# A change to a kernel

A Trainium2 kernel in Tile for eight cores. Each change is traced through the code before it is run; then its result is given, and at the end why.

## The inputs

From the reference program:

~~~python
kernel_name = 'mk_perceiver_d1_seqx_r8_3b9205'
~~~

The reference program's inputs, by name, type and shape, before any split over the cores:

~~~text
x: bfloat16 [32, 64, 512]
ctx_4096: bfloat16 [32, 128, 512]
L0_xattn_Wq_d: bfloat16 [512, 64]
L0_xattn_W_qk: bfloat16 [64, 512]
L0_xattn_Wkv_d: bfloat16 [512, 32]
L0_xattn_Wv_u: bfloat16 [32, 512]
L0_attn_Wqkv: bfloat16 [512, 384]
L0_attn_bqkv: bfloat16 [384]
L0_attn_Wo: bfloat16 [128, 512]
L0_attn_bo: bfloat16 [512]
L0_ffn_weight: bfloat16 [512, 512]
L0_ffn_hadamard: bfloat16 [512, 512]
~~~

## The kernel

This version passes the check below.

~~~python
import math
from concourse import bass, mybir
from concourse.libnrt import PhysicalAddress, logical_to_physical_core_id
from concourse.replica_groups import get_dma_mask_from_physical
F32 = mybir.dt.float32
BF16 = mybir.dt.bfloat16
ALU = mybir.AluOpType
ACT = mybir.ActivationFunctionType
AX = mybir.AxisListType
ENG = mybir.EngineType
N_CORES = 8
T = 2
NB = 4
E = 512
EC = 4
H = 16
LKV = 32
LQ = 64
D = 128
MAGIC = 192.0
BIG = 1.0e30
QC = 3 * D // N_CORES
RW = E // N_CORES
WM = QC + RW
COL = 0.48
LAT = 200.0
SAME = 130.0
WINDOW = 250.0
SWITCH = 108.0
FIRST = 800.0
FILL = 0.6
BANKS = 7
TICK = 3413.0
COLUMNS = 3300
SHIFT = {}
def input_shard_spec():
    ax = ("core_a", "core_b", "hbm")
    return {
        "x": (ax, None, None),
        "ctx_4096": (ax, None, None),
        "L0_attn_Wqkv": (None, ax),
        "L0_ffn_weight": (ax, None),
        "L0_ffn_hadamard": (None, ax),
    }
class Plan:
    def __init__(self):
        self.ops = []
        self.writers = {}
        self.bonus = 0.0
    def op(self, engs, fn, reads=(), writes=(), alloc=None, lat=None, bonus=0.0, mode="f"):
        alloc = alloc or {}
        deps = set()
        for n in list(reads) + list(writes):
            deps.update(self.writers.get(n, ()))
        k = len(self.ops)
        for n in reads:
            assert n in self.writers, n
        for n in writes:
            self.writers.setdefault(n, []).append(k)
        names = [n for n in list(reads) + list(writes) if n.startswith("P:")]
        self.ops.append(
            dict(k=k, engs=engs, fn=fn, deps=deps, alloc=alloc, lat=lat, bonus=bonus + self.bonus + SHIFT.get(k, 0.0), ps=set(names), writes=writes, mode=mode)
        )
    def schedule(self):
        ops = self.ops
        tail = [0.0] * len(ops)
        succ = [[] for _ in ops]
        for o in ops:
            for d in o["deps"]:
                succ[d].append(o["k"])
        for o in reversed(ops):
            own = min(o["engs"].values())
            tail[o["k"]] = own + max(((o["lat"] or LAT) + tail[s] for s in succ[o["k"]]), default=0.0)
        users = {}
        for o in ops:
            for n in o["ps"]:
                users[n] = users.get(n, 0) + 1
        free = {}
        end = {}
        on = {}
        mode = "f"
        bank_free = [0.0] * BANKS
        bank_of = {}
        ps_end = {}
        left = set(range(len(ops)))
        sched = []
        while left:
            cands = []
            for k in left:
                o = ops[k]
                if any(d in left for d in o["deps"]):
                    continue
                bank = 0.0
                if o["alloc"]:
                    av = sorted(b for b in bank_free if b is not None)
                    if len(av) < len(o["alloc"]):
                        continue
                    bank = av[len(o["alloc"]) - 1]
                opts = []
                for e, d in o["engs"].items():
                    ready = max(
                        (end[q] + (ops[q]["lat"] or (LAT if on[q] != e or e == "P" else SAME)) for q in o["deps"]),
                        default=0.0,
                    )
                    s0 = max(ready, bank, free.get(e, 0.0))
                    if e == "P" and o["mode"] != mode:
                        d += SWITCH
                    opts.append((s0 + d, s0, e))
                fin, s0, e = min(opts)
                cands.append((s0, -(tail[k] + o["bonus"]), k, e, fin))
            assert cands, "no bank for any operation"
            first = min(cands)
            near = [c for c in cands if c[3] == first[3] and c[0] <= first[0] + WINDOW]
            best = min(near, key=lambda c: (c[1], c[2]))
            best = (None, best[2], best[3], best[0], best[4])
            _, k, eng, start, fin = best
            o = ops[k]
            left.discard(k)
            free[eng] = fin
            if eng == "P":
                mode = o["mode"]
            end[k] = fin
            on[k] = eng
            for n in o["alloc"]:
                b = min((v, i) for i, v in enumerate(bank_free) if v is not None)[1]
                bank_free[b] = None
                bank_of[n] = b
            for n in o["ps"]:
                users[n] -= 1
                ps_end[n] = max(ps_end.get(n, 0.0), fin)
                if not users[n]:
                    bank_free[bank_of[n]] = ps_end[n] + LAT
            sched.append((start, len(sched), k, eng))
        sched.sort()
        return sched, bank_of, end
    def order(self):
        ops = self.ops
        sched, bank_of, end = self.schedule()
        fill = {}
        pe = [(start, k) for start, _, k, eng in sched if eng == "P"]
        load = []
        for a, (start, k) in enumerate(pe):
            m = ops[k]["mode"]
            load.append((start, end[k], {"s": 512, "t": 288, "v": 528}.get(m, (end[k] - start) / COL)))
            if not a:
                continue
            t, before = end[pe[a - 1][1]], ops[pe[a - 1][1]]["mode"]
            gap = start - t - (0.0 if before == m == "f" else 2 * SWITCH)
            n = int(gap * FILL / (64 * COL))
            if n >= 2:
                fill[k] = 64 * n
                load.append((t, start, 64 * n))
        w = pe[0][0]
        while w < pe[-1][0]:
            def count():
                return sum(c * max(0.0, min(b, w + TICK) - max(a, w)) / (b - a) for a, b, c in load)
            room = [
                (ops[k]["mode"] != "f" or ops[pe[a - 1][1]]["mode"] != "f", end[pe[a - 1][1]] - start, k, start)
                for a, (start, k) in enumerate(pe)
                if a and w + 0.3 * TICK <= start < w + TICK
            ]
            for _, _, k, start in sorted(room):
                need = COLUMNS - count()
                if need <= 0:
                    break
                n = min(256, 64 * int(need / 64 + 1))
                fill[k] = fill.get(k, 0) + n
                load.append((start, start + n * COL, n))
            w += TICK / 2
        out = []
        for start, _, k, eng in sched:
            if k in fill:
                out.append((None, eng, fill[k]))
            out.append((ops[k], eng, start))
        return out, bank_of
def kernel(tc, ins, outs):
    nc = tc.nc
    out = outs[0]
    V, S, G, P = nc.vector, nc.scalar, nc.gpsimd, nc.tensor
    with (
        tc.tile_pool(name="sb", bufs=1) as cp,
        tc.tile_pool(name="ps", bufs=1, space=bass.MemoryType.PSUM) as pp,
    ):
        def ct(shape, dt, name):
            return cp.tile(shape, dt, name=name, tag=name)
        parts = [(0, 0, E), (1, 0, E // 2), (1, E // 2, E)]
        rec = [ct([128, N_CORES, b - a], BF16, f"rec{k}") for k, (_, a, b) in enumerate(parts)]
        pl = Plan()
        R = {}
        vars_ = {}
        def copy(eng, dst, src):
            if eng == "A":
                S.activation(out=dst, in_=src, func=ACT.Copy)
            else:
                V.tensor_copy(out=dst, in_=src)
        def both(n):
            return {"A": 55 + n / 1.2, "D": 65 + n / 0.96}
        def both16(n):
            return {"A": 55 + n / 1.2, "D": 65 + n / 1.92}
        def transposed(name, src, dst, n, reads, writes, evac=copy):
            k = n // len(writes)
            for h, w in enumerate(writes):
                pn = f"P:{name}{h}"
                def tr(eng, h=h, pn=pn):
                    for c in range(k):
                        P.transpose(R[pn][:, c, :], src[:, (h * k + c) * 128 : (h * k + c + 1) * 128], ident[:])
                pl.op(
                    {"P": k * 128 * COL}, tr, (reads if len(writes) == 1 else [reads[min(h, len(reads) - 1)]]) + ["ident"],
                    [pn], alloc={pn: ([128, k, 128], BF16)},
                )
                pl.op(
                    both16(k * 128), lambda eng, h=h, pn=pn: evac(eng, dst[:, h * k : h * k + k], R[pn][:]), [pn], [w]
                )
        def stats(name, src, reads):
            st = ct([128, len(src), 6], F32, name + "st")
            mv = ct([128, 2], F32, name + "mv")
            ve = vars_[name] = ct([128, 1], F32, name + "ve")
            r = ct([128, 1], F32, name + "r")
            for k, (s, rd) in enumerate(zip(src, reads)):
                pl.op(
                    {"D": 70 + E / len(src) / 0.96}, lambda eng, k=k, s=s: V.bn_stats(out=st[:, k, :], in_=s),
                    [rd], [f"{name}st{k}"],
                )
            def aggr(eng):
                V.bn_aggr(out=mv[:], in_=st[:])
                V.tensor_scalar(out=ve[:], in0=mv[:, 1:2], scalar1=1e-5, scalar2=None, op0=ALU.add)
            pl.op(
                {"D": 270}, aggr,
                [f"{name}st{k}" for k in range(len(src))], [name + "mv", name + "ve"],
            )
            def power(eng):
                G.tensor_tensor(out=r[:], in0=ve[:], in1=half[:], op=ALU.pow)
            pl.op(
                {"G": 510}, power,
                [name + "mv", "half"], [name + "r"],
            )
            return r
        def load(name, shape, src, q, dt=BF16, dst=None, lat=2000.0, reads=()):
            t = dst if dst is not None else ct(shape, dt, name)
            eng = {"SP": nc.sync, "A": S, "G": G}[q]
            pl.op({q: 390.0}, lambda _: eng.dma_start(out=t if dst is not None else t[:], in_=src), reads, [name], lat=lat, bonus=4e6 - 1e4 * len(pl.ops))
            return t
        def chunks(ap):
            return ap[:, :].rearrange("(c p) n -> p c n", p=128)
        xs = ins["x"][:, :, :].rearrange("b s e -> (b s) e").rearrange("(t p) e -> p t e", p=128)
        x = ct([128, T, E], BF16, "x")
        ctx = ct([128, NB, E], BF16, "ctx")
        def ctx_src(b):
            return ins["ctx_4096"][b, :, :]
        load("x0", None, xs[:, 0, :], "SP", dst=x[:, 0, :])
        wq = load("wq", [128, EC, LQ], chunks(ins["L0_xattn_Wq_d"]), "A")
        load("ctx0", None, ctx_src(0), "SP", dst=ctx[:, 0, :])
        load("ctx1", None, ctx_src(1), "SP", dst=ctx[:, 1, :])
        wkv = load("wkv", [128, EC, LKV], chunks(ins["L0_xattn_Wkv_d"]), "SP")
        load("x1", None, xs[:, 1, :], "SP", dst=x[:, 1, :])
        wqk = ct([128, H * LKV], BF16, "wqk")
        wvu = ct([128, E], BF16, "wvu")
        def pads(eng):
            V.memset(wqk[:], 0.0)
            V.memset(wvu[:], 0.0)
        pl.op({"D": 550}, pads, (), ["wqkz", "wvuz"], bonus=5e5)
        load("wqk", None, ins["L0_xattn_W_qk"][:, :], "SP", dst=wqk[0:LQ, :], reads=["wqkz"])
        load("ctx2", None, ctx_src(2), "SP", dst=ctx[:, 2, :])
        load("ctx3", None, ctx_src(3), "SP", dst=ctx[:, 3, :])
        load("wvu", None, ins["L0_xattn_Wv_u"][:, :], "SP", dst=wvu[0:LKV, :], reads=["wvuz"])
        wm = ct([128, EC, WM], BF16, "wm")
        load("wqkv", None, chunks(ins["L0_attn_Wqkv"]), "SP", dst=wm[:, :, 0:QC])
        load("had", None, chunks(ins["L0_ffn_hadamard"]), "SP", dst=wm[:, :, QC:WM])
        fw = load("fw", [RW, E], ins["L0_ffn_weight"][:, :], "SP")
        bqb = load("bqb", [128, 3 * D], ins["L0_attn_bqkv"][:].partition_broadcast(128), "SP")
        wo = load("wo", [128, E], ins["L0_attn_Wo"][:, :], "SP")
        bob = load("bob", [128, E], ins["L0_attn_bo"][:].partition_broadcast(128), "SP")
        ident = ct([128, 128], BF16, "ident")
        avg = ct([128, 128], BF16, "avg")
        half = ct([128, 1], F32, "half")
        magc = ct([128, 1], F32, "magc")
        ma = ct([128, 128], BF16, "ma")
        mb = ct([128, 128], BF16, "mb")
        sel4 = ct([128, 4], F32, "sel4")
        sel = ct([128, 4, 128], BF16, "sel")
        nm = [[ct([128, 128], BF16, f"nm{t}{g}") for g in range(2)] for t in range(T)]
        cqt = [ct([128, 128], BF16, f"cqt{t}") for t in range(T)]
        vt = [ct([128, H, LKV + 1], BF16, f"v{b}") for b in range(NB)]
        dummy = ct([128, 1], F32, "dummy")
        def consts_a(eng):
            G.memset(ident[:], 1.0)
            G.affine_select(
                out=ident[:], in_=ident[:], compare_op=ALU.is_equal, fill=0.0, base=0,
                pattern=[[-1, 128]], channel_multiplier=1,
            )
        def consts_b(eng):
            V.memset(avg[:], 1.0 / E)
            V.memset(half[:], -0.5)
            V.memset(magc[:], MAGIC)
        def consts_c(eng):
            V.memset(ma[:], 0.0)
            V.memset(mb[:], 0.0)
            V.memset(ma[0:1, 0:64], 1.0)
            V.memset(ma[32:33, 64:128], 1.0)
            V.memset(mb[0:1, 64:128], -BIG)
            V.memset(mb[32:33, 0:64], -BIG)
        def consts_z(eng):
            for t in range(T):
                for g in range(2):
                    G.memset(nm[t][g][:], 0.0)
                G.memset(cqt[t][:], 0.0)
        def consts_s(eng):
            V.tensor_reduce(
                out=sel4[:], in_=ident[:].rearrange("p (i j) -> p j i", j=32)[:, 0:4, :],
                axis=AX.X, op=ALU.add,
            )
            V.tensor_copy(out=sel[:], in_=sel4[:].unsqueeze(2).to_broadcast([128, 4, 128]))
        def consts_v(eng):
            for b in range(NB):
                G.memset(vt[b][:, :, LKV : LKV + 1], 1.0)
        def warm_act(eng):
            S.activation(out=dummy[:], in_=magc[:], func=ACT.Exp, scale=-1.0)
        pl.op({"D": 250}, consts_b, (), ["avg", "magc", "half"], bonus=1e6)
        pl.op({"G": 500}, consts_a, (), ["ident"], bonus=1e6)
        pl.op({"A": 1500}, warm_act, ["magc"], ["dummy"], bonus=2e6)
        junk = ct([128, E], BF16, "junk")
        spun = pp.tile([128, E], F32, name="spun", tag="spun")
        def spin(n):
            while n > 0:
                m = min(n, E)
                P.matmul(spun[:, 0:m], lhsT=junk[:, 0:128], rhs=junk[:, 0:m], start=True, stop=True)
                n -= m
        def warm_pe(eng):
            spin(4 * E + E // 2)
        pl.op({"D": 270}, lambda eng: V.memset(junk[:], 0.0), (), ["junk"], bonus=2e6)
        pl.op({"P": 1920}, warm_pe, ["junk"], ["spun"], bonus=2e6)
        pl.op({"D": 700}, consts_c, (), ["ma", "mb"], bonus=9e5)
        pl.op({"G": 600}, consts_z, (), ["nm0", "nm1", "zq0", "zq1"], bonus=9e5)
        pl.op({"D": 700}, consts_s, ["ident"], ["sel"], bonus=8e5)
        pl.op({"G": 500}, consts_v, (), [f"one{b}" for b in range(NB)], bonus=5e5)
        wkv4 = ct([128, EC, 4, LKV], BF16, "wkv4")
        pl.op(
            {"D": 200},
            lambda eng: V.tensor_copy(
                out=wkv4[:], in_=wkv[:].unsqueeze(2).to_broadcast([128, EC, 4, LKV])
            ),
            ["wkv"], ["wkv4"],
        )
        def colmean(name, w, n):
            pn = "P:m" + name
            def mm(eng):
                for c in range(EC):
                    P.matmul(R[pn][:], lhsT=avg[:], rhs=w[:, c, :], start=c == 0, stop=c == EC - 1)
            pl.op({"P": EC * n * COL}, mm, [name, "avg"], [pn], alloc={pn: ([128, n], F32)})
            return pn
        wqc = ct([128, EC, LQ], BF16, "wqc")
        pm = colmean("wq", wq, LQ)
        pl.op(
            {"D": 350},
            lambda eng: V.tensor_tensor(
                out=wqc[:], in0=wq[:], in1=R[pm][:].unsqueeze(1).to_broadcast([128, EC, LQ]), op=ALU.subtract
            ),
            ["wq", pm], ["wqc"],
        )
        mine_m = ct([128, EC, WM], BF16, "mine_m")
        every_m = ct([128, N_CORES, EC, WM], BF16, "every_m")
        mine_t = ct([128, EC, RW], BF16, "mine_t")
        every_t = ct([128, N_CORES, EC, RW], BF16, "every_t")
        def exchange(k, every, mine, reads, write):
            def send(eng):
                cc.remote_dma_broadcast_einops(
                    every[:].rearrange("p r c n -> p r (c n)"), mine[:].rearrange("p c n -> p (c n)"),
                    remote_sem=cc.sems[k], repeat="R p f -> S p R f",
                )
            def wait(eng):
                cc.wait_inc(cc.sems[k], 16, acquire=[every[:]])
            pl.op({"G": 300}, send, reads, [write + "s"], lat=4500)
            pl.op({"G": 100}, wait, [write + "s"], [write])
        def shared_weights():
            pn = "P:wm"
            mean = ct([128, WM], BF16, "wmean")
            def mm(eng):
                for c in range(EC):
                    P.matmul(R[pn][:], lhsT=avg[:], rhs=wm[:, c, :], start=c == 0, stop=c == EC - 1)
            pl.op({"P": EC * WM * COL}, mm, ["wqkv", "had", "avg"], [pn], alloc={pn: ([128, WM], F32)})
            pl.op(both(WM), lambda eng: copy(eng, mean[:], R[pn][:]), [pn], ["wmean"])
            pl.op(
                {"G": EC * WM * 1.95},
                lambda eng: G.tensor_tensor(
                    out=mine_m[:], in0=wm[:], in1=mean[:].unsqueeze(1).to_broadcast([128, EC, WM]), op=ALU.subtract
                ),
                ["wqkv", "had", "wmean"], ["mine_m"],
            )
            exchange(0, every_m, mine_m, ["mine_m"], "every_m")
            asum = ct([RW, 1], F32, "asum")
            sw = ct([RW, 1], F32, "sw")
            th = ct([RW, 2], F32, "th")
            t1 = ct([RW, E], BF16, "t1")
            t2 = ct([RW, E], BF16, "t2")
            tq = ct([RW, E], BF16, "tq")
            pl.op(
                {"A": 640},
                lambda eng: S.activation(out=t1[:], in_=fw[:], func=ACT.Abs, accum_out=asum[:]),
                ["fw"], ["asum"],
            )
            def small(eng):
                G.tensor_scalar(out=sw[:], in0=asum[:], scalar1=1.0 / E, scalar2=1e-5, op0=ALU.mult, op1=ALU.max)
                G.tensor_scalar(out=th[:, 0:1], in0=sw[:], scalar1=0.5, scalar2=None, op0=ALU.mult)
                G.tensor_scalar(out=th[:, 1:2], in0=sw[:], scalar1=-0.5, scalar2=None, op0=ALU.mult)
            pl.op({"G": 600}, small, ["asum"], ["th"])
            for k, (tt, cmp) in enumerate(((t1, ALU.is_gt), (t2, ALU.is_lt))):
                pl.op(
                    {"G": 2000},
                    lambda eng, k=k, tt=tt, cmp=cmp: G.tensor_scalar(
                        out=tt[:], in0=fw[:], scalar1=th[:, k : k + 1], scalar2=sw[:], op0=cmp, op1=ALU.mult
                    ),
                    ["fw", "th"], [f"t{k}"],
                )
            pl.op(
                {"G": 1100},
                lambda eng: G.tensor_tensor(out=tq[:], in0=t1[:], in1=t2[:], op=ALU.subtract), ["t0", "t1"], ["tq"],
            )
            pt = "P:tq"
            def tr(eng):
                for c in range(EC):
                    P.transpose(R[pt][:, c, :], tq[:, c * 128 : (c + 1) * 128], ident[0:RW, 0:RW])
            pl.op({"P": 4 * 70}, tr, ["tq", "ident"], [pt], alloc={pt: ([128, EC, RW], BF16)})
            pl.op(both16(256), lambda eng: copy(eng, mine_t[:], R[pt][:]), [pt], ["mine_t"])
            exchange(1, every_t, mine_t, ["mine_t"], "every_t")
        ckt = [ct([128, 2, 128], BF16, f"ckt{t}") for t in range(T)]
        def keys(t):
            cT = ct([128, EC, 2, 128], BF16, f"cT{t}")
            for bb in range(2):
                b = 2 * t + bb
                transposed(f"ctxT{b}", ctx[:, b, :], cT[:, :, bb, :], EC, [f"ctx{b}"], [f"cT{t}"])
            pn = f"P:k{t}"
            def mm(eng):
                for c in range(EC):
                    P.matmul(
                        R[pn][:], lhsT=wkv4[:, c, :, :].rearrange("p a b -> p (a b)"), rhs=cT[:, c, :, :],
                        start=c == 0, stop=c == EC - 1,
                    )
            pl.op({"P": EC * 256 * COL}, mm, [f"cT{t}", "wkv4"], [pn], alloc={pn: ([128, 2, 128], F32)})
            pl.op(both(256), lambda eng: copy(eng, ckt[t][:], R[pn][:]), [pn], [f"ckt{t}"])
        def values(t):
            for bb in range(2):
                b = 2 * t + bb
                pn = f"P:v{b}"
                pl.op(
                    {"P": 512 * COL},
                    lambda eng, bb=bb, pn=pn: P.matmul(
                        R[pn][:], lhsT=ckt[t][:, bb, :], rhs=wvu[:], start=True, stop=True
                    ),
                    [f"ckt{t}", "wvu"], [pn], alloc={pn: ([128, H, LKV], F32)},
                )
                pl.op(
                    both(512), lambda eng, b=b, pn=pn: copy(eng, vt[b][:, :, 0:LKV], R[pn][:]),
                    [pn, f"one{b}"], [f"vt{b}"],
                )
        cws = [ct([128, 4, 128], BF16, f"cw{t}") for t in range(T)]
        def queries(t):
            xt = ct([128, EC, 128], BF16, f"xt{t}")
            transposed(f"xT{t}", x[:, t, :], xt[:], EC, [f"x{t}"], [f"xt{t}", f"xu{t}"])
            r = stats(f"a{t}", [x[:, t, :]], [f"x{t}"])
            pq, pt, pw = f"P:q{t}", f"P:qt{t}", f"P:w{t}"
            cq = ct([128, LQ], BF16, f"cq{t}")
            def mm(eng):
                for c in range(EC):
                    P.matmul(R[pq][:], lhsT=xt[:, c, :], rhs=wqc[:, c, :], start=c == 0, stop=c == EC - 1)
            pl.op({"P": EC * 40}, mm, [f"xt{t}", f"xu{t}", "wqc"], [pq], alloc={pq: ([128, LQ], F32)})
            pl.op(
                {"D": 200},
                lambda eng: V.tensor_scalar(
                    out=cq[:], in0=R[pq][:], scalar1=r[:], scalar2=1.0 / math.sqrt(LKV), op0=ALU.mult, op1=ALU.mult
                ),
                [pq, f"a{t}r"], [f"cq{t}"],
            )
            pl.op(
                {"P": 60}, lambda eng: P.transpose(R[pt][:], cq[:], ident[:]),
                [f"cq{t}", "ident"], [pt], alloc={pt: ([LQ, 128], BF16)},
            )
            pl.op(
                both16(128), lambda eng: copy(eng, cqt[t][0:LQ, :], R[pt][:]), [pt, f"zq{t}"], [f"cqt{t}"]
            )
            for h in range(2):
                ph = f"{pw}{h}"
                def mm2(eng, h=h, ph=ph):
                    for j in range(2):
                        q = 2 * h + j
                        P.matmul(
                            R[ph][:, j, :], lhsT=wqk[:, q * 128 : (q + 1) * 128], rhs=cqt[t][:], start=True, stop=True
                        )
                pl.op({"P": 256 * COL}, mm2, [f"cqt{t}", "wqk"], [ph], alloc={ph: ([128, 2, 128], F32)})
                pl.op(
                    both(256), lambda eng, h=h, ph=ph: copy(eng, cws[t][:, 2 * h : 2 * h + 2, :], R[ph][:]),
                    [ph], [f"cw{t}"],
                )
        x1 = [ct([128, E], BF16, f"xx1{t}") for t in range(T)]
        tmps = [[ct([128, 8, LKV], BF16, f"tmp{t}{g}") for g in range(2)] for t in range(T)]
        def cross_attention(t):
            cw = cws[t]
            nt = ct([128, 128], BF16, f"nt{t}")
            pts = [ct([128, 4, 128], BF16, f"pt{t}{i}") for i in range(4)]
            sn = [f"P:s{t}{i}" for i in range(4)]
            def scores(eng, pair):
                for j in range(4):
                    for bb in range(2):
                        for i in pair:
                            rows = slice(32 * i, 32 * i + 32)
                            P.matmul(
                                R[sn[i]][64 * bb : 64 * bb + 64, j, :],
                                lhsT=cw[rows, j, 64 * bb : 64 * bb + 64], rhs=ckt[t][rows, bb, :],
                                start=True, stop=True,
                            )
            for pair in ((0, 1), (2, 3)):
                pl.op(
                    {"P": 330}, lambda eng, pair=pair: scores(eng, pair), [f"cw{t}", f"ckt{t}"],
                    [sn[i] for i in pair], alloc={sn[i]: ([128, 4, 128], F32) for i in pair}, mode="s",
                )
                for i in pair:
                    pl.op(
                        {"D": 610},
                        lambda eng, i=i: V.tensor_reduce(
                            out=nm[t][i // 2][:, 32 * i : 32 * i + 4], in_=R[sn[i]][:], axis=AX.X, op=ALU.max, negate=True
                        ),
                        [sn[i], f"nm{t}"], [f"nm{t}{i}"],
                    )
                half = slice(32 * pair[0], 32 * pair[0] + 64)
                pn = f"P:n{t}{pair[0]}"
                pl.op(
                    {"P": 60},
                    lambda eng, g=pair[0] // 2, pn=pn: P.transpose(R[pn][:], nm[t][g][:], ident[:]),
                    [f"nm{t}{i}" for i in pair] + ["ident"], [pn], alloc={pn: ([128, 128], BF16)},
                )
                pl.op(
                    both16(128), lambda eng, half=half, pn=pn: copy(eng, nt[half, :], R[pn][half, :]),
                    [pn], [f"nt{t}{pair[0]}"],
                )
                tn = [f"P:t{t}{i}" for i in range(4)]
                def shifted(eng, pair=pair, tn=tn):
                    for bb in range(2):
                        for i in pair:
                            rows = slice(32 * i, 32 * i + 32)
                            P.matmul(
                                R[tn[i]][:, :, 64 * bb : 64 * bb + 64], lhsT=ckt[t][rows, bb, :],
                                rhs=cw[rows, :, 64 * bb : 64 * bb + 64],
                                start=bb == 0, stop=False, skip_group_check=True,
                            )
                    for j in range(4):
                        for i in pair:
                            P.matmul(
                                R[tn[i]][:, j, :], lhsT=sel[32 * i : 32 * i + 4, j, :],
                                rhs=nt[32 * i : 32 * i + 4, :],
                                start=False, stop=j == 3, skip_group_check=True,
                            )
                pl.op(
                    {"P": 630}, shifted, [f"cw{t}", f"ckt{t}", f"nt{t}{pair[0]}", "sel"],
                    [tn[i] for i in pair], alloc={tn[i]: ([128, 4, 128], F32) for i in pair}, mode="t",
                )
                for i in pair:
                    pl.op(
                        {"A": 490},
                        lambda eng, i=i, tn=tn: S.activation(out=pts[i][:], in_=R[tn[i]][:], func=ACT.Exp),
                        [tn[i]], [f"pt{t}{i}"],
                    )
            on = [f"P:o{t}{g}" for g in range(2)]
            for g in range(2):
                def pv(eng, g=g):
                    for j in (2 * g, 2 * g + 1):
                        for i in range(4):
                            for bb in range(2):
                                h = 4 * j + i
                                P.matmul(
                                    R[on[g]][64 * bb : 64 * bb + 64, h - 8 * g, :],
                                    lhsT=pts[i][:, j, 64 * bb : 64 * bb + 64], rhs=vt[2 * t + bb][:, h, :],
                                    start=True, stop=True,
                                )
                pl.op(
                    {"P": 350}, pv, [f"pt{t}{i}" for i in range(4)] + [f"vt{2 * t}", f"vt{2 * t + 1}"],
                    [on[g]], alloc={on[g]: ([128, 8, LKV + 1], F32)}, mode="v",
                )
                rs = ct([128, 8], F32, f"rs{t}{g}")
                tmp = tmps[t][g]
                cols = slice(256 * g, 256 * g + 256)
                pl.op(
                    {"D": 140}, lambda eng, g=g, rs=rs: V.reciprocal(out=rs[:], in_=R[on[g]][:, :, LKV]),
                    [on[g]], [f"rs{t}{g}"],
                )
                pl.op(
                    {"D": 340},
                    lambda eng, g=g, rs=rs, tmp=tmp: V.tensor_tensor(
                        out=tmp[:], in0=R[on[g]][:, :, 0:LKV],
                        in1=rs[:].unsqueeze(2).to_broadcast([128, 8, LKV]), op=ALU.mult,
                    ),
                    [on[g], f"rs{t}{g}"], [f"tmp{t}{g}"],
                )
                pl.op(
                    {"D": 200, "G": 620},
                    lambda eng, tmp=tmp, cols=cols: (G if eng == "G" else V).tensor_tensor(
                        out=x1[t][:, cols], in0=tmp[:].rearrange("p a b -> p (a b)"), in1=x[:, t, cols], op=ALU.add
                    ),
                    [f"tmp{t}{g}", f"x{t}"], [f"X1{t}{g}"],
                )
        x2 = [ct([128, E], BF16, f"xx2{t}") for t in range(T)]
        x2t = [ct([128, EC, 128], BF16, f"x2t{t}") for t in range(T)]
        def attention(t):
            X1 = [f"X1{t}0", f"X1{t}1"]
            xt = ct([128, EC, 128], BF16, f"x1t{t}")
            for g in range(2):
                pn = f"P:x1T{t}{g}"
                def tr(eng, g=g, pn=pn):
                    for k in range(2):
                        c = 2 * g + k
                        P.matmul(
                            R[pn][:, k, :], lhsT=tmps[t][g][:, 4 * k : 4 * k + 4, :].rearrange("p a b -> p (a b)"),
                            rhs=ident[:], start=True, stop=False,
                        )
                        P.matmul(
                            R[pn][:, k, :], lhsT=x[:, t, 128 * c : 128 * c + 128], rhs=ident[:], start=False, stop=True
                        )
                pl.op(
                    {"P": 512 * COL}, tr, [f"tmp{t}{g}", f"x{t}", "ident"], [pn], alloc={pn: ([128, 2, 128], F32)}
                )
                pl.op(
                    both(256), lambda eng, g=g, pn=pn: copy(eng, xt[:, 2 * g : 2 * g + 2, :], R[pn][:]),
                    [pn], [f"x1t{t}"],
                )
            r = stats(f"b{t}", [x1[t][:, 0:256], x1[t][:, 256:512]], X1)
            xb = ct([128, E], BF16, f"xb{t}")
            pl.op(
                {"G": 1110, "D": 340},
                lambda eng: (G if eng == "G" else V).tensor_tensor(
                    out=xb[:], in0=x1[t][:], in1=bob[:], op=ALU.add
                ),
                X1 + ["bob"], [f"xb{t}"],
            )
            pq = f"P:u{t}"
            def mm(eng):
                for c in range(EC):
                    P.matmul(R[pq][:], lhsT=xt[:, c, :], rhs=every_m[:, :, c, 0:QC], start=c == 0, stop=c == EC - 1)
            pl.op({"P": EC * 384 * COL}, mm, [f"x1t{t}", "every_m"], [pq], alloc={pq: ([128, 3 * D], F32)})
            qkv = ct([128, 3 * D], BF16, f"qkv{t}")
            for nm_, a, b in (("qk", 0, 2 * D), ("vv", 2 * D, 3 * D)):
                pl.op(
                    {"D": 120 + (b - a) / 0.96},
                    lambda eng, a=a, b=b: V.scalar_tensor_tensor(
                        out=qkv[:, a:b], in0=R[pq][:, a:b], scalar=r[:], in1=bqb[:, a:b], op0=ALU.mult, op1=ALU.add
                    ),
                    [pq, f"b{t}r", "bqb"], [f"{nm_}{t}"],
                )
            qkt = ct([128, 2, 128], BF16, f"qkt{t}")
            def scaled(eng, dst, src):
                c = float(D) ** -0.25
                if eng == "A":
                    S.activation(out=dst, in_=src, func=ACT.Copy, scale=c)
                else:
                    V.tensor_scalar(out=dst, in0=src, scalar1=c, scalar2=None, op0=ALU.mult)
            transposed(f"qkT{t}", qkv, qkt[:], 2, [f"qk{t}"], [f"qkt{t}"], evac=scaled)
            vt_ = ct([128, 1, 128], BF16, f"vt_{t}")
            transposed(f"vT{t}", qkv[:, 2 * D : 3 * D], vt_[:], 1, [f"vv{t}"], [f"vvT{t}"])
            vo = ct([128, E], BF16, f"vo{t}")
            pv = f"P:vo{t}"
            pl.op(
                {"P": 512 * COL},
                lambda eng: P.matmul(R[pv][:], lhsT=vt_[:, 0, :], rhs=wo[:], start=True, stop=True),
                [f"vvT{t}", "wo"], [pv], alloc={pv: ([128, E], F32)},
            )
            for g in range(2):
                cols = slice(256 * g, 256 * g + 256)
                pl.op(both(256), lambda eng, cols=cols: copy(eng, vo[:, cols], R[pv][:, cols]), [pv], [f"vo{t}"])
            sn = f"P:z{t}"
            def score(eng):
                P.matmul(R[sn][:], lhsT=qkt[:, 0, :], rhs=qkt[:, 1, :], start=True, stop=False)
                P.matmul(R[sn][:], lhsT=ma[:], rhs=mb[:], start=False, stop=True)
            pl.op({"P": 120}, score, [f"qkt{t}", "ma", "mb"], [sn], alloc={sn: ([128, 128], F32)})
            n2 = ct([128, 1], F32, f"n2{t}")
            pl.op(
                {"D": 200},
                lambda eng: V.tensor_reduce(out=n2[:], in_=R[sn][:], axis=AX.X, op=ALU.max, negate=True),
                [sn], [f"n2{t}"],
            )
            p = ct([128, 128], BF16, f"p{t}")
            pn = ct([128, 128], BF16, f"pn{t}")
            su = ct([128, 1], F32, f"su{t}")
            pl.op(
                {"A": 340},
                lambda eng: S.activation(out=p[:], in_=R[sn][:], func=ACT.Exp, bias=n2[:], accum_out=su[:]),
                [sn, f"n2{t}"], [f"p{t}", f"su{t}"],
            )
            rs = ct([128, 1], F32, f"r2{t}")
            def normal(eng):
                V.reciprocal(out=rs[:], in_=su[:])
                V.tensor_scalar(out=pn[:], in0=p[:], scalar1=rs[:], scalar2=None, op0=ALU.mult)
            pl.op({"D": 370}, normal, [f"p{t}", f"su{t}"], [f"pn{t}"])
            ptt = ct([128, 1, 128], BF16, f"ptt{t}")
            transposed(f"pT{t}", pn, ptt[:], 1, [f"pn{t}"], [f"ptt{t}"])
            py, px = f"P:py{t}", f"P:px{t}"
            xt2 = x2t[t]
            def res_t(eng):
                for c in range(EC):
                    P.matmul(
                        R[px][:, c, :], lhsT=xb[:, 128 * c : 128 * c + 128], rhs=ident[:],
                        start=c == 0, stop=False, skip_group_check=True,
                    )
            def att_t(eng):
                for c in range(EC):
                    P.matmul(
                        R[px][:, c, :], lhsT=vo[:, 128 * c : 128 * c + 128], rhs=ptt[:, 0, :],
                        start=False, stop=c == EC - 1, skip_group_check=True,
                    )
            def res(eng):
                P.matmul(R[py][:], lhsT=ident[:], rhs=xb[:], start=True, stop=False)
            def att(eng):
                P.matmul(R[py][:], lhsT=ptt[:, 0, :], rhs=vo[:], start=False, stop=True)
            pl.op({"P": 512 * COL}, res_t, [f"xb{t}", "ident"], [px], alloc={px: ([128, EC, 128], F32)})
            pl.op({"P": 512 * COL}, att_t, [f"vo{t}", f"ptt{t}", px], [px])
            for g in range(2):
                pl.op(
                    both(256), lambda eng, g=g: copy(eng, xt2[:, 2 * g : 2 * g + 2, :], R[px][:, 2 * g : 2 * g + 2, :]),
                    [px], [f"x2t{t}{g}"],
                )
            pl.op({"P": 512 * COL}, res, [f"xb{t}", "ident"], [py], alloc={py: ([128, E], F32)})
            pl.op({"P": 512 * COL}, att, [f"vo{t}", f"ptt{t}", py], [py])
            for g in range(2):
                cols = slice(256 * g, 256 * g + 256)
                pl.op(both(256), lambda eng, cols=cols: copy(eng, x2[t][:, cols], R[py][:, cols]), [py], [f"X2{t}{g}"])
        ys = [ct([128, E], BF16, f"y{t}") for t in range(T)]
        def ffn(t):
            X2 = [f"X2{t}0", f"X2{t}1"]
            xt = x2t[t]
            r = stats(f"c{t}", [x2[t][:, 0:256], x2[t][:, 256:512]], X2)
            il = ct([128, 1], F32, f"il{t}")
            ves = ct([128, 1], F32, f"ves{t}")
            ve = vars_[f"c{t}"]
            pl.op(
                {"D": 80},
                lambda eng: V.tensor_scalar(
                    out=ves[:], in0=ve[:], scalar1=(1.0 / 7e5) ** 2, scalar2=None, op0=ALU.mult
                ),
                [f"c{t}ve"], [f"ves{t}"],
            )
            pl.op(
                {"G": 510}, lambda eng: G.tensor_tensor(out=il[:], in0=ves[:], in1=half[:], op=ALU.pow),
                [f"ves{t}", "half"], [f"il{t}"], bonus=2000.0,
            )
            am = ct([128, 2], F32, f"am{t}")
            rc = ct([128, 1], F32, f"rc{t}")
            m7 = ct([128, 1], F32, f"m7{t}")
            qs = ct([128, 1], F32, f"qs{t}")
            sc = ct([128, 1], F32, f"sc{t}")
            qm = ct([128, E], BF16, f"qm{t}")
            q = ct([128, E], BF16, f"q{t}")
            qt = ct([128, EC, 128], BF16, f"qt{t}")
            pus = [f"P:h{t}{h}" for h in range(2)]
            for h in range(2):
                pu = pus[h]
                def mm(eng, h=h, pu=pu):
                    for c in range(EC):
                        P.matmul(
                            R[pu][:], lhsT=xt[:, c, :], rhs=every_m[:, 4 * h : 4 * h + 4, c, QC:WM],
                            start=c == 0, stop=c == EC - 1,
                        )
                pl.op(
                    {"P": EC * 256 * COL}, mm, [f"x2t{t}0", f"x2t{t}1", "every_m"], [pu], alloc={pu: ([128, 256], F32)}
                )
                pl.op(
                    {"D": 340},
                    lambda eng, h=h, pu=pu: V.tensor_reduce(
                        out=am[:, h : h + 1], in_=R[pu][:], axis=AX.X, op=ALU.max, apply_absolute_value=True
                    ),
                    [pu], [f"am{t}{h}"],
                )
            def tiny(eng):
                V.tensor_scalar(
                    out=m7[:], in0=am[:, 1:2], scalar1=am[:, 0:1], scalar2=1.0 / 7.0, op0=ALU.max, op1=ALU.mult
                )
                V.reciprocal(out=rc[:], in_=m7[:])
            pl.op({"D": 340}, tiny, [f"am{t}0", f"am{t}1"], [f"rc{t}"])
            pl.op(
                {"D": 80}, lambda eng: V.tensor_tensor(out=qs[:], in0=rc[:], in1=il[:], op=ALU.min),
                [f"rc{t}", f"il{t}"], [f"qs{t}"],
            )
            pl.op(
                {"G": 240},
                lambda eng: G.tensor_scalar(
                    out=sc[:], in0=m7[:], scalar1=r[:], scalar2=1e-5 / 7.0, op0=ALU.mult, op1=ALU.max
                ),
                [f"rc{t}", f"c{t}r"], [f"sc{t}"],
            )
            def quant(eng, h):
                cols = slice(256 * h, 256 * h + 256)
                if eng == "A":
                    S.activation(out=qm[:, cols], in_=R[pus[h]][:], func=ACT.Identity, scale=qs[:], bias=magc[:])
                else:
                    V.tensor_scalar(
                        out=qm[:, cols], in0=R[pus[h]][:], scalar1=qs[:], scalar2=MAGIC, op0=ALU.mult, op1=ALU.add
                    )
            def clamp(eng, h):
                cols = slice(256 * h, 256 * h + 256)
                V.tensor_scalar(
                    out=q[:, cols], in0=qm[:, cols], scalar1=MAGIC + 7.0, scalar2=MAGIC - 8.0, op0=ALU.min, op1=ALU.max
                )
            for h in range(2):
                pl.op(
                    {"A": 450, "D": 400}, lambda eng, h=h: quant(eng, h), [pus[h], f"qs{t}", "magc"], [f"qm{t}{h}"]
                )
                pl.op({"D": 140}, lambda eng, h=h: clamp(eng, h), [f"qm{t}{h}"], [f"q{t}{h}"])
            def shift(eng, dst, src):
                if eng == "A":
                    S.activation(out=dst, in_=src, func=ACT.Copy, bias=-MAGIC)
                else:
                    V.tensor_scalar(out=dst, in0=src, scalar1=MAGIC, scalar2=None, op0=ALU.subtract)
            transposed(
                f"qT{t}", q, qt[:], EC, [f"q{t}0", f"q{t}1"], [f"qt{t}0", f"qt{t}1"], evac=shift
            )
            for h in range(2):
                py = f"P:y{t}{h}"
                cols = slice(256 * h, 256 * h + 256)
                def mm2(eng, h=h, py=py):
                    for c in range(EC):
                        P.matmul(
                            R[py][:], lhsT=qt[:, c, :], rhs=every_t[:, 4 * h : 4 * h + 4, c, :],
                            start=c == 0, stop=c == EC - 1,
                        )
                pl.op(
                    {"P": EC * 256 * COL}, mm2, [f"qt{t}0", f"qt{t}1", "every_t"], [py], alloc={py: ([128, 256], F32)}
                )
                pl.op(
                    {"D": 400},
                    lambda eng, py=py, cols=cols: V.scalar_tensor_tensor(
                        out=ys[t][:, cols], in0=R[py][:], scalar=sc[:], in1=x2[t][:, cols], op0=ALU.mult, op1=ALU.add
                    ),
                    [py, f"sc{t}", X2[h]], [f"Y{t}{h}"],
                )
            for k, (tt, a, b) in enumerate(parts):
                if tt == t:
                    reads = [f"Y{t}{h}" for h in range(2) if a <= 256 * h < b]
                    pl.op({"G": 500}, lambda eng, k=k: gather(k), reads, [f"G{k}"], lat=3000)
                    pl.op({"ST": 2500 * (b - a) / E}, lambda eng: None, [f"G{k}"], [f"ST{k}"])
        osrc = out[:, :, :].rearrange("b s e -> (b s) e").rearrange("(r t p) e -> p r t e", t=T, p=128)
        groups = [
            [(1, 2), (3, 4), (5, 6, 7)],
            [(1, 2), (3, 4), (5, 6, 7)],
            [(1, 2), (3, 4), (5, 6), (7,)],
        ]
        sem_of = {}
        for k, g in enumerate(groups):
            for ranks in g:
                n = 2 + len(set(sem_of.values()))
                sem_of.update({(k, r): n for r in ranks})
        def gather(k):
            t, a, b = parts[k]
            for arm in tc.SwitchCoreId([ENG.Pool, ENG.SP], n=256):
                rank = arm.logical % 8
                node = arm.node_id_4
                root = arm.logical - rank
                dst = logical_to_physical_core_id(root % 128, node, trn_type="TRN2")
                if rank:
                    pa = PhysicalAddress.from_phys(dst, node_id=node)
                    cc.remote_dma(
                        rec[k][:, rank, :], ys[t][:, a:b], remote_sem=cc.sems[sem_of[k, rank]],
                        pid=pa.pnc, routing_id=pa.rid,
                        dma_engine_mask=get_dma_mask_from_physical(arm.pa.phys, dst),
                    )
                else:
                    if not k:
                        cc.wait_entry_barrier(synchronizes=[r[:] for r in rec])
                    if b == E:
                        G.dma_start(out=osrc[:, 0, t, :], in_=ys[t][:])
                    for ranks in groups[k]:
                        n = 0
                        for r in ranks:
                            src = logical_to_physical_core_id((root + r) % 128, node, trn_type="TRN2")
                            n += bin(get_dma_mask_from_physical(src, dst)).count("1")
                        lo, hi = ranks[0], ranks[-1] + 1
                        cc.wait_inc(cc.sems[sem_of[k, lo]], n, acquire=[rec[k][:, lo:hi, :]])
                        nc.sync.dma_start(out=osrc[:, lo:hi, t, a:b], in_=rec[k][:, lo:hi, :])
        for stage in (keys, queries, values, cross_attention, attention, ffn):
            for t in range(T):
                pl.bonus = 0.0 if t else FIRST
                stage(t)
                pl.bonus = 0.0
            if stage is values:
                shared_weights()
        sched, bank_of = pl.order()
        with tc.collective(
            replica_groups=[list(range(N_CORES))], shared_outs=[r[:] for r in rec] + [every_m[:], every_t[:]],
            sems=2 + len(set(sem_of.values())),
        ) as cc:
            with tc.manual_schedule():
                for o, eng, n in sched:
                    if o is None:
                        spin(n)
                        continue
                    for pn, (shape, dt) in o["alloc"].items():
                        R[pn] = pp.tile(shape, dt, name="ps", tag=f"b{bank_of[pn]}")
                    o["fn"](eng)
~~~

## The check

Each version is built for the chip and then run in the instruction-level simulator with its race detector on. The run must end, and the outputs must be finite and agree with the reference within bounds. A version can fail by a data race, a semaphore race, a deadlock, NaN or inf, wrong values, a read of memory that it has not written, or a refusal by the build. The simulator fills memory that was never written with NaN and refuses most reads of bytes that still belong to an earlier tile. Tile gives a tile its slot at its first write; tiles of one tag take their slots in the order in which the code first writes them, while other ready work may be reordered; a deadlock over slots is found when the kernel is built.

## Change 1, to the kernel above

~~~diff
--- before.py
+++ after.py
@@ -446,7 +446,7 @@
                     lambda eng, bb=bb, pn=pn: P.matmul(
                         R[pn][:], lhsT=ckt[t][:, bb, :], rhs=wvu[:], start=True, stop=True
                     ),
-                    [f"ckt{t}", "wvu"], [pn], alloc={pn: ([128, H, LKV], F32)},
+                    [f"ckt{t}", "wvu"], [pn], alloc={pn: ([128, H, LKV], BF16)},
                 )
                 pl.op(
                     both(512), lambda eng, b=b, pn=pn: copy(eng, vt[b][:, :, 0:LKV], R[pn][:]),
~~~

### Trace

1. The diff has one hunk, in `values(t)`. The PSUM tile `P:v{b}` for b = 0..3 changes from `([128, H, LKV], F32)` to `([128, H, LKV], BF16)`. The shape stays [128, 16, 32]. The tag stays `b{bank_of[pn]}`, chosen by the scheduler. No semaphore, index, dependency or cost changes.

2. Who writes the tile: `P.matmul(R[pn][:], lhsT=ckt[t][:, bb, :], rhs=wvu[:], start=True, stop=True)`. For t=0, bb=0 the operands are `ckt0[:, 0, :]`, [128, 128] BF16, and `wvu`, [128, 512] BF16. The output is now [128, 16, 32] BF16, which is 1024 bytes per partition instead of 2048. For t=1, bb=1 (b=3) the shapes are identical. It is a plain matmul, not a transpose.

3. Is a BF16 output legal for a matmul on this chip? The Trainium skill's PSUM page lists TensorE's writes as fp32 out on TRN2, except transposes, which write the input dtype uncast. It gives bf16 matmul output to the later generation only. So the operand is outside what that page allows for the chip. How the violation surfaces depends on whether the builder enforces it: the page states a hardware fact and shows no builder message.

4. Which other BF16 PSUM tiles does the code hold? `transposed` allocates `([128, k, 128], BF16)` and writes with `P.transpose`; `P:qt{t}` is `([LQ, 128], BF16)`, also by `P.transpose`; `P:n{t}{pair[0]}` and `P:tq` likewise. Each one is a transpose of a BF16 source, matching the exception. Every `P.matmul` destination in the code is F32: `P:m…`, `P:wm`, `P:k`, `P:q`, `P:w`, `P:s`, `P:t`, `P:o`, `P:x1T`, `P:u`, `P:vo`, `P:z`, `px`, `py`, `P:h`, `P:y`, and `spun`. In `attention`, `tr` uses `P.matmul` against `ident` as a transpose with an F32 tile. After the change the four `P:v` tiles are the only BF16 matmul destinations.

5. Would it be numerically harmful if accepted? The contraction is one matmul with `start=True, stop=True`, so nothing accumulates over instructions. The reader is `copy(eng, vt[b][:, :, 0:LKV], R[pn][:])`, whose destination `vt` is BF16. Rounding F32 to BF16 would then happen at the PSUM write rather than at the copy; the second conversion is exact. The values in `vt` would be the same, given the same rounding. That closes wrong values for an accepting simulator.

6. Does the reader face a dtype problem? VectorE and ScalarE may read PSUM at any dtype aligned to its element size, by the same page; the tile begins at a bank start. The read is fine on both engines in `both(512)`.

7. Do banks or order change? `schedule` uses `engs`, `deps`, `alloc` names, `lat`, `mode` and `bonus`; it uses `len(o["alloc"])` and the names, never the dtype. So `sched` and `bank_of` are unchanged. A tag's slot is sized to its largest tile, and each PSUM tile is padded to a bank. The tags still cycle through at most 7 banks plus `spun`, 8 in all. No deadlock and no collision arises from this.

8. Unwritten bytes: the matmul writes all 16×32 = 512 columns and the copy reads exactly those, so each 2-byte element read is one the matmul wrote. The upper 1024 bytes of the bank are not read through this tile. This closes.

9. Written bits: `start=True` clears the whole bank and overwrites. Whichever tile takes that bank next begins with its own `start=True` or a transpose, so stale bits from the narrower output do not feed a sum.

10. Weighing: races, slots, values and reads all close. What stands is the operand dtype of the four `P:v` matmuls, which the Trainium skill excludes for this chip and which is met first, at instruction construction, on every schedule. Whether the build itself checks it is not printed; an accepting build would give the same `vt` values by step 5. The stated hardware rule, and the code's consistent use of F32 for every other matmul output, favour a refusal at build, with a pass as the remaining possibility.

Verdict before the run: the build refuses it (chance of passing: 25 in 100).

### Result

The version was refused by the build.

~~~text
AssertionError: matmul output must be fp32 out.dtype=bfloat16
~~~

## Trying a fix

Steps 3 and 10 found it: `out.dtype=bfloat16` is the dtype of `P:v{b}`, which `P.matmul` in `values` writes. Of TensorE's writes a BF16 PSUM tile needs `P.transpose` as its writer, so the product must first pass through F32 and a BF16 SBUF copy. No other matmul has this output.

~~~diff
--- before.py
+++ after.py
@@ -442,10 +442,22 @@
                 b = 2 * t + bb
                 pn = f"P:v{b}"
-                pl.op(
-                    {"P": 512 * COL},
-                    lambda eng, bb=bb, pn=pn: P.matmul(
-                        R[pn][:], lhsT=ckt[t][:, bb, :], rhs=wvu[:], start=True, stop=True
-                    ),
-                    [f"ckt{t}", "wvu"], [pn], alloc={pn: ([128, H, LKV], BF16)},
+                pf = f"P:vf{b}"
+                vf = ct([128, EC, 128], BF16, f"vf{b}")
+                def mm(eng, bb=bb, pf=pf):
+                    for c in range(EC):
+                        P.matmul(
+                            R[pf][:, c, :], lhsT=wvu[:, c * 128 : (c + 1) * 128], rhs=ckt[t][:, bb, :],
+                            start=True, stop=True,
+                        )
+                pl.op({"P": 512 * COL}, mm, [f"ckt{t}", "wvu"], [pf], alloc={pf: ([128, EC, 128], F32)})
+                pl.op(both(512), lambda eng, vf=vf, pf=pf: copy(eng, vf[:], R[pf][:]), [pf], [f"vf{b}"])
+                def tr(eng, vf=vf, pn=pn):
+                    for c in range(EC):
+                        P.transpose(
+                            R[pn][:, 4 * c : 4 * c + 4, :].rearrange("p a b -> p (a b)"), vf[:, c, :], ident[:]
+                        )
+                pl.op(
+                    {"P": 512 * COL}, tr,
+                    [f"vf{b}", "ident"], [pn], alloc={pn: ([128, H, LKV], BF16)},
                 )
                 pl.op(
~~~

Each matmul now writes F32 and only transposes of BF16 data write `P:v{b}`. Row r of chunk c becomes column 128c + r, so the heads keep their places and the values are rounded once. Four SBUF tiles add 4096 bytes per partition. Each of the two PSUM tiles is freed by its copy, so banks should suffice. The main risk is the changed schedule, with a lesser one in the rearranged transpose output. Chance of passing: 87 in 100.

The patched version passed the check.

The pass bears out that the patch cures the fault: the product lands in F32, and `P:v{b}` stays BF16 with transposes as its writers. It gives up the short path, adding per block one more PSUM tile, one SBUF tile, one copy, three more matmuls (four in place of one) and four transposes. Restoring F32 in `alloc` is the other place to mend, but takes back the change. The patched version was not run on a chip.

## Why change 1 failed

The deciding rule is the one in the message, and the Trainium skill's PSUM page states the same: on trn2 TensorE writes fp32 to PSUM, except for transposes, which write the input dtype. Before the change these lines were protected by the F32 entry in `alloc`, with the rounding to BF16 left to `copy`. The build refuses the failing version, so no program exists.

The trace in hindsight. The forecast was right. Step 3 decided it, by setting the BF16 output of a plain matmul against the fp32 rule for trn2; step 4 supported it by sorting the PSUM tiles by their writers, and a recount agrees.

Step 10 left open whether the build checks the rule; the result settles that it does. Step 5's case of an accepting simulator was not run. The patched version keeps BF16 value tiles in PSUM by step 4's exception, as outputs of transposes.

To carry over. When a change alters the dtype of a PSUM tile, find the instruction that writes it: on trn2 a plain matmul needs an fp32 output, and of TensorE's writes only a transpose, of BF16 input, may have a BF16 output.
